# First full version of the DLRM tower kernel: embedding gather, two-layer CIN folded into symmetric pair and triple products, and the top MLP, with hand-placed semaphores

A Trainium2 kernel in raw Bass, reviewed for correctness before it was run.

## The reference

~~~python
import numpy as np
import jax
import jax.numpy as jnp
def _softmax(x, axis=-1):
    return jax.nn.softmax(x, axis=axis)
def _gelu(x):
    return jax.nn.gelu(x, approximate=True)
def _silu(x):
    return jax.nn.silu(x)
def _sigmoid(x):
    return jax.nn.sigmoid(x)
def _layernorm(x, axis=-1, eps=1e-05):
    m = jnp.mean(x, axis=axis, keepdims=True)
    v = jnp.var(x, axis=axis, keepdims=True)
    return (x - m) / jnp.sqrt(v + eps)
def _scatter_add(tgt, idx, src, axis=0):
    return tgt.at[idx].add(src)
def _segment_sum(src, seg, n):
    return jax.ops.segment_sum(src, seg, n)
kernel_name = 'mk_dlrm_tower_d1_rec_r8_059f27'
def setup_inputs(seed: int=0):
    np.random.seed(seed)
    _w = jnp.asarray
    def _rec_inputs():
        import jax
        import jax.numpy as jnp
        _tk = jax.random.key(seed)
        dense_ctx = jax.random.normal(jax.random.fold_in(_tk, 190), (2048, 16), jnp.float32)
        ids = jnp.stack([jax.random.randint(jax.random.fold_in(_tk, 200 + f), (2048,), 0, v, jnp.int32) for f, v in enumerate([12500, 1000, 1250, 1250, 1250, 1000, 12500, 1250, 12500, 1250, 12500, 12500, 12500, 125000, 12500, 125000, 1000, 12500, 125000, 12500, 125000, 1250, 1250, 125000, 1250, 1250])], axis=1)
        tbl_0 = 0.05 * jax.random.normal(jax.random.fold_in(_tk, 500 + 0), (12500, 32), jnp.float32)
        tbl_1 = 0.05 * jax.random.normal(jax.random.fold_in(_tk, 500 + 1), (1000, 32), jnp.float32)
        tbl_2 = 0.05 * jax.random.normal(jax.random.fold_in(_tk, 500 + 2), (1250, 32), jnp.float32)
        tbl_3 = 0.05 * jax.random.normal(jax.random.fold_in(_tk, 500 + 3), (1250, 32), jnp.float32)
        tbl_4 = 0.05 * jax.random.normal(jax.random.fold_in(_tk, 500 + 4), (1250, 32), jnp.float32)
        tbl_5 = 0.05 * jax.random.normal(jax.random.fold_in(_tk, 500 + 5), (1000, 32), jnp.float32)
        tbl_6 = 0.05 * jax.random.normal(jax.random.fold_in(_tk, 500 + 6), (12500, 32), jnp.float32)
        tbl_7 = 0.05 * jax.random.normal(jax.random.fold_in(_tk, 500 + 7), (1250, 32), jnp.float32)
        tbl_8 = 0.05 * jax.random.normal(jax.random.fold_in(_tk, 500 + 8), (12500, 32), jnp.float32)
        tbl_9 = 0.05 * jax.random.normal(jax.random.fold_in(_tk, 500 + 9), (1250, 32), jnp.float32)
        tbl_10 = 0.05 * jax.random.normal(jax.random.fold_in(_tk, 500 + 10), (12500, 32), jnp.float32)
        tbl_11 = 0.05 * jax.random.normal(jax.random.fold_in(_tk, 500 + 11), (12500, 32), jnp.float32)
        tbl_12 = 0.05 * jax.random.normal(jax.random.fold_in(_tk, 500 + 12), (12500, 32), jnp.float32)
        tbl_13 = 0.05 * jax.random.normal(jax.random.fold_in(_tk, 500 + 13), (125000, 32), jnp.float32)
        tbl_14 = 0.05 * jax.random.normal(jax.random.fold_in(_tk, 500 + 14), (12500, 32), jnp.float32)
        tbl_15 = 0.05 * jax.random.normal(jax.random.fold_in(_tk, 500 + 15), (125000, 32), jnp.float32)
        tbl_16 = 0.05 * jax.random.normal(jax.random.fold_in(_tk, 500 + 16), (1000, 32), jnp.float32)
        tbl_17 = 0.05 * jax.random.normal(jax.random.fold_in(_tk, 500 + 17), (12500, 32), jnp.float32)
        tbl_18 = 0.05 * jax.random.normal(jax.random.fold_in(_tk, 500 + 18), (125000, 32), jnp.float32)
        tbl_19 = 0.05 * jax.random.normal(jax.random.fold_in(_tk, 500 + 19), (12500, 32), jnp.float32)
        tbl_20 = 0.05 * jax.random.normal(jax.random.fold_in(_tk, 500 + 20), (125000, 32), jnp.float32)
        tbl_21 = 0.05 * jax.random.normal(jax.random.fold_in(_tk, 500 + 21), (1250, 32), jnp.float32)
        tbl_22 = 0.05 * jax.random.normal(jax.random.fold_in(_tk, 500 + 22), (1250, 32), jnp.float32)
        tbl_23 = 0.05 * jax.random.normal(jax.random.fold_in(_tk, 500 + 23), (125000, 32), jnp.float32)
        tbl_24 = 0.05 * jax.random.normal(jax.random.fold_in(_tk, 500 + 24), (1250, 32), jnp.float32)
        tbl_25 = 0.05 * jax.random.normal(jax.random.fold_in(_tk, 500 + 25), (1250, 32), jnp.float32)
        _rk = jax.random.fold_in(_tk, 7)
        W_top1 = 0.0606339 * jax.random.normal(jax.random.fold_in(_tk, 801), (272, 512), jnp.float32)
        W_top2 = 0.0441942 * jax.random.normal(jax.random.fold_in(_tk, 802), (512, 256), jnp.float32)
        W_top3 = 0.0625 * jax.random.normal(jax.random.fold_in(_tk, 803), (256, 1), jnp.float32)
        b_top1 = jnp.zeros((512,), jnp.float32)
        b_top2 = jnp.zeros((256,), jnp.float32)
        return (dense_ctx, ids, tbl_0, tbl_1, tbl_2, tbl_3, tbl_4, tbl_5, tbl_6, tbl_7, tbl_8, tbl_9, tbl_10, tbl_11, tbl_12, tbl_13, tbl_14, tbl_15, tbl_16, tbl_17, tbl_18, tbl_19, tbl_20, tbl_21, tbl_22, tbl_23, tbl_24, tbl_25, W_top1, b_top1, W_top2, b_top2, W_top3)
    dense_ctx, ids, tbl_0, tbl_1, tbl_2, tbl_3, tbl_4, tbl_5, tbl_6, tbl_7, tbl_8, tbl_9, tbl_10, tbl_11, tbl_12, tbl_13, tbl_14, tbl_15, tbl_16, tbl_17, tbl_18, tbl_19, tbl_20, tbl_21, tbl_22, tbl_23, tbl_24, tbl_25, W_top1, b_top1, W_top2, b_top2, W_top3 = _rec_inputs()
    def _L0_rec_setup():
        import jax, jax.numpy as jnp
        import numpy as np
        M_FIELDS = 26
        H1 = 128
        H2 = 128
        BATCH = 256
        EMB_K = 32
        def _cin_layer(x_prev, x0, W, b):
            return jnp.einsum('bik,bjk,hij->bhk', x_prev, x0, W) + b[None, :, None]
        key = jax.random.key(seed)
        k0, k1, k2, k3, k4 = jax.random.split(key, 5)
        inputs = jax.random.normal(k0, (BATCH, M_FIELDS, EMB_K), dtype=jnp.float32)
        W1 = jax.random.normal(k1, (H1, M_FIELDS, M_FIELDS), dtype=jnp.float32) * 0.05
        b1 = jax.random.normal(k2, (H1,), dtype=jnp.float32) * 0.05
        W2 = jax.random.normal(k3, (H2, H1, M_FIELDS), dtype=jnp.float32) * 0.05
        b2 = jax.random.normal(k4, (H2,), dtype=jnp.float32) * 0.05
        return {'inputs': inputs, 'W1': W1, 'b1': b1, 'W2': W2, 'b2': b2}
    _L0_rec_all = _L0_rec_setup()
    _L0_rec_in = {k: v for k, v in _L0_rec_all.items() if k in ('W1', 'b1', 'W2', 'b2')}
    del _L0_rec_all
    return {'dense_ctx': dense_ctx, 'ids': ids, 'tbl_0': tbl_0, 'tbl_1': tbl_1, 'tbl_2': tbl_2, 'tbl_3': tbl_3, 'tbl_4': tbl_4, 'tbl_5': tbl_5, 'tbl_6': tbl_6, 'tbl_7': tbl_7, 'tbl_8': tbl_8, 'tbl_9': tbl_9, 'tbl_10': tbl_10, 'tbl_11': tbl_11, 'tbl_12': tbl_12, 'tbl_13': tbl_13, 'tbl_14': tbl_14, 'tbl_15': tbl_15, 'tbl_16': tbl_16, 'tbl_17': tbl_17, 'tbl_18': tbl_18, 'tbl_19': tbl_19, 'tbl_20': tbl_20, 'tbl_21': tbl_21, 'tbl_22': tbl_22, 'tbl_23': tbl_23, 'tbl_24': tbl_24, 'tbl_25': tbl_25, 'W_top1': W_top1, 'b_top1': b_top1, 'W_top2': W_top2, 'b_top2': b_top2, 'W_top3': W_top3, 'L0_rec_W1': _L0_rec_in['W1'], 'L0_rec_b1': _L0_rec_in['b1'], 'L0_rec_W2': _L0_rec_in['W2'], 'L0_rec_b2': _L0_rec_in['b2']}
def reference(dense_ctx, ids, tbl_0, tbl_1, tbl_2, tbl_3, tbl_4, tbl_5, tbl_6, tbl_7, tbl_8, tbl_9, tbl_10, tbl_11, tbl_12, tbl_13, tbl_14, tbl_15, tbl_16, tbl_17, tbl_18, tbl_19, tbl_20, tbl_21, tbl_22, tbl_23, tbl_24, tbl_25, W_top1, b_top1, W_top2, b_top2, W_top3, L0_rec_W1, L0_rec_b1, L0_rec_W2, L0_rec_b2):
    import jax
    import jax.numpy as jnp
    def _L0_rec_ref(inputs, W1, b1, W2, b2):
        import jax, jax.numpy as jnp
        import numpy as np
        M_FIELDS = 26
        H1 = 128
        H2 = 128
        BATCH = 256
        EMB_K = 32
        def _cin_layer(x_prev, x0, W, b):
            return jnp.einsum('bik,bjk,hij->bhk', x_prev, x0, W) + b[None, :, None]
        x1 = _cin_layer(inputs, inputs, W1, b1)
        x2 = _cin_layer(x1, inputs, W2, b2)
        res = jnp.concatenate([x1, x2], axis=1)
        return jnp.sum(res, axis=-1)
    e = jnp.stack([tbl_0[ids[:, 0]], tbl_1[ids[:, 1]], tbl_2[ids[:, 2]], tbl_3[ids[:, 3]], tbl_4[ids[:, 4]], tbl_5[ids[:, 5]], tbl_6[ids[:, 6]], tbl_7[ids[:, 7]], tbl_8[ids[:, 8]], tbl_9[ids[:, 9]], tbl_10[ids[:, 10]], tbl_11[ids[:, 11]], tbl_12[ids[:, 12]], tbl_13[ids[:, 13]], tbl_14[ids[:, 14]], tbl_15[ids[:, 15]], tbl_16[ids[:, 16]], tbl_17[ids[:, 17]], tbl_18[ids[:, 18]], tbl_19[ids[:, 19]], tbl_20[ids[:, 20]], tbl_21[ids[:, 21]], tbl_22[ids[:, 22]], tbl_23[ids[:, 23]], tbl_24[ids[:, 24]], tbl_25[ids[:, 25]]], axis=1)
    z = _L0_rec_ref(e, L0_rec_W1, L0_rec_b1, L0_rec_W2, L0_rec_b2)
    z = z.reshape(z.shape[0], -1)
    h = jnp.concatenate([z, dense_ctx], axis=1)
    h = jnp.maximum(h @ W_top1 + b_top1, 0.0)
    h = jnp.maximum(h @ W_top2 + b_top2, 0.0)
    y = h @ W_top3
    return y
_drawn_inputs = setup_inputs
def setup_inputs(seed=0):
    import zlib
    import numpy as np
    out = dict(_drawn_inputs(seed))
    spreads = {'b_top1': (0.0, 2.0), 'b_top2': (0.0, 0.8)}
    factors = {'tbl_0': 8.0,
     'tbl_1': 8.0,
     'tbl_2': 8.0,
     'tbl_3': 8.0,
     'tbl_4': 8.0,
     'tbl_5': 8.0,
     'tbl_6': 8.0,
     'tbl_7': 8.0,
     'tbl_8': 8.0,
     'tbl_9': 8.0,
     'tbl_10': 8.0,
     'tbl_11': 8.0,
     'tbl_12': 8.0,
     'tbl_13': 8.0,
     'tbl_14': 8.0,
     'tbl_15': 8.0,
     'tbl_16': 8.0,
     'tbl_17': 8.0,
     'tbl_18': 8.0,
     'tbl_19': 8.0,
     'tbl_20': 8.0,
     'tbl_21': 8.0,
     'tbl_22': 8.0,
     'tbl_23': 8.0,
     'tbl_24': 8.0,
     'tbl_25': 8.0,
     'L0_rec_W1': 8.0,
     'L0_rec_W2': 4.227,
     'dense_ctx': 6.219}
    for name, (base, spread) in spreads.items():
        noise = np.random.default_rng([zlib.crc32(name.encode()), seed]).standard_normal(out[name].shape)
        drawn = base * np.exp(spread * noise) if base else spread * noise
        out[name] = jnp.asarray(drawn.astype(out[name].dtype))
    for name, factor in factors.items():
        out[name] = (out[name] * factor).astype(out[name].dtype)
    return out
~~~

## The kernel

A first version; none has passed the check yet.

The kernel computes the whole tower in fp32 without forming the CIN layers. W1 and W2 are combined on chip into weights over unordered field triples, and each batch block needs the sums over k of pair and triple products. DVE forms the pair products. TensorE contracts them against a block-diagonal copy of the embeddings, four samples per matmul, and ACT moves the results into `T0` and `T1`. A block of 256 rows then runs through the folded weights and the three MLP layers, with gathers for later tiles overlapping.

~~~python
from contextlib import ExitStack
import concourse.bass as bass
from concourse import mybir
F32 = mybir.dt.float32
I32 = mybir.dt.int32
U32 = mybir.dt.uint32
ALU = mybir.AluOpType
ACT = mybir.ActivationFunctionType
P = 128
F = 26
K = 32
Q4 = P // K
NB = 2048
BLK = 2 * P
BLOCKS = NB // BLK
OCT = 4
H = 128
D1, D2, DC = 512, 256, 16
NA, NX = 13, 5
NY = NA - 2
J0 = NY
def triangle(lo, hi):
    return [(l, l + 1, l, hi) for l in range(lo, hi)]
SEG_A = [(0, NX, NX, NY), (NY, NA, 0, NY), (NY, NY + 1, NY, NA), (NY + 1, NA, NY + 1, NA)]
SEG_XY = triangle(0, NX) + triangle(NX, NY)
SEG_B = triangle(NA, F)
def place(segs, c):
    out = []
    for s in segs:
        out.append((c,) + s)
        c += (s[1] - s[0]) * (s[3] - s[2])
    return out, c
PA, C_XY = place(SEG_A, F)
PXY, C_B = place(SEG_XY, C_XY)
PB, NQ = place(SEG_B, C_B)
R0 = C_B
R1 = NQ - C_XY
N0 = F - J0 + 1
N1 = F + 1
GJ = 9
S_J0, S_U, S_G0, S_J1 = 0, F - J0, F - J0 + 1, F - J0 + 2
S_G1, S_AB = S_J1 + F, S_J1 + F + 1
NS = S_AB + 2
V1W = F * F + 2
def weight_scale(np):
    pair = {}
    for c, l0, l1, m0, m1 in PA + PXY + PB:
        for l in range(l0, l1):
            for m in range(m0, m1):
                pair[c + (l - l0) * (m1 - m0) + m - m0] = (min(l, m), max(l, m))
    w = np.zeros((P, NS), np.float32)
    times = {1: 6, 2: 2, 3: 1}
    for r in range(F, R0):
        l, m = pair[r]
        w[r, S_G0] = 0.5 if l == m else 1.0
        for j in range(max(J0, m), F):
            w[r, S_J0 + j - J0] = 1.0 / times[len({l, m, j})]
    w[:F, S_U] = 1.0
    for r in range(R1):
        l, m = pair[C_XY + r]
        if l >= NA:
            w[r, S_G1] = 0.5 if l == m else 1.0
        for j in range(F):
            own = (j < NA or j >= m) if l >= NA else (j < NY and (j >= m or j < NX <= l))
            if own:
                w[r, S_J1 + j] = 1.0 / times[len({l, m, j})]
    w[:GJ * NA, S_AB] = 1.0
    w[:(F - NA - GJ) * NA, S_AB + 1] = 1.0
    return w
def dlrm_program(nc, ids, tables, dense_t, w1, w2t, b1, b2, wt1, bt1, wt2, bt2, wt3, scale, ident, out):
    with ExitStack() as ctx:
        def sb(name, shape, dt=F32):
            return ctx.enter_context(nc.sbuf_tensor(name + "_sb", shape, dt))
        def sem(name):
            return ctx.enter_context(nc.semaphore(name))
        bank = ctx.enter_context(nc.psum_tensor("bank", [P, 8, 512], F32))
        shared = sb("shared", [P, max(F * V1W, (N0 + N1) * BLK + NS * H)])
        V1 = shared[:, 0:F * V1W].rearrange("p (j x) -> p j x", x=V1W)
        V1p = V1[:, :, 0:F * F].rearrange("p j (l m) -> p j l m", m=F)
        T0 = shared[:, 0:N0 * BLK].rearrange("p (j b) -> p j b", b=BLK)
        T1 = shared[:, N0 * BLK:(N0 + N1) * BLK].rearrange("p (j b) -> p j b", b=BLK)
        V = shared[:, (N0 + N1) * BLK:(N0 + N1) * BLK + NS * H].rearrange("p (s h) -> p s h", h=H)
        Qb = [sb(f"products{u}", [P, max(NQ * K, NS * P)]) for u in range(2)]
        Q = [q[:, 0:NQ * K].rearrange("p (c b) -> p c b", b=K) for q in Qb]
        SP = Qb[1][:, 0:NS * P].rearrange("p (s r) -> p s r", r=P)
        BD = [sb(f"blockdiag{u}", [P, K, Q4, N1]) for u in range(2)]
        E = [sb(f"embedding{u}", [P, F * K]) for u in range(2)]
        idx_all = sb("idx_all", [P, NB // P, F], I32)
        idx = [sb(f"idx{u}", [P, F], I32) for u in range(2)]
        GA = sb("gram_ab", [P, 2, BLK])
        w1_sb = sb("w1", [P, F, F])
        w1s = sb("w1_sym", [P, V1W])
        w2_sb = sb("w2", [P, F, H])
        scale_sb = sb("scale", [P, NS])
        ident_sb = sb("ident", [P, P])
        b_sb = sb("cin_bias", [P, 2])
        bk_sb = sb("cin_bias_k", [P, 2])
        dense_sb = sb("dense", [DC, NB])
        wt1_sb = sb("w_top1", [P, 2, D1])
        wt1d_sb = sb("w_top1_dense", [DC, D1])
        bt1_sb = sb("b_top1", [P, D1 // P])
        wt2_sb = sb("w_top2", [P, D1 // P, D2])
        bt2_sb = sb("b_top2", [P, D2 // P])
        wt3_sb = sb("w_top3", [P, D2 // P])
        z_sb = sb("z", [P, 2, BLK])
        h1_sb = sb("h1", [P, D1 // P, BLK])
        h2_sb = sb("h2", [P, D2 // P, BLK])
        y_sb = sb("y", [1, BLK])
        s_ids = sem("ids_loaded")
        s_wload = sem("cin_weights_loaded")
        s_tload = sem("top_weights_loaded")
        s_zero = sem("zeroed")
        s_w1s = sem("w1_sym_ready")
        s_v1 = sem("v1_products_ready")
        s_v1a = sem("v1_copied_by_act")
        s_v1d = sem("v1_copied_by_dve")
        s_add = sem("weight_sums_step")
        s_vt = sem("weights_transposed")
        s_v = sem("weights_scaled")
        s_bk = sem("cin_bias_ready")
        s_idx = [sem(f"tile_indices_copied{u}") for u in range(2)]
        s_emb = [sem(f"embeddings_gathered{u}") for u in range(2)]
        s_et = [sem(f"embeddings_transposed{u}") for u in range(2)]
        s_q = [sem(f"products_ready{u}") for u in range(2)]
        s_bd = [sem(f"blockdiag_ready{u}") for u in range(2)]
        s_p0 = sem("octet_rows0_ready")
        s_p1 = [sem(f"octet_rows1_ready{u}") for u in range(2)]
        s_e0 = [sem(f"rows0_copied{r}") for r in range(2)]
        s_e1 = [sem(f"rows1_copied{r}") for r in range(2)]
        s_gab = sem("gram_ab_moved")
        s_z = sem("z_ready")
        s_za = sem("z1_copied_by_act")
        s_zd = sem("z2_copied_by_dve")
        s_h1 = sem("h1_ready")
        s_h1a = sem("h1_copied_by_act")
        s_h1d = sem("h1_copied_by_dve")
        s_h2 = sem("h2_ready")
        s_h2a = sem("h2_copied_by_act")
        s_h2d = sem("h2_copied_by_dve")
        s_y = sem("y_ready")
        s_yd = sem("y_copied_by_dve")
        s_out = sem("y_stored")
        GATHERED = 16 * F
        W_LOADS = 16 * 7
        T_LOADS = 16 * 7
        QUADS = -(-NS // 4)
        block = ctx.enter_context(nc.Block())
        @block.sync
        def _(sp):
            sp.dma_start(idx_all[:], ids.rearrange("(t p) f -> p t f", p=P)).then_inc(s_ids, 16)
            for dst, src in ((w1_sb[:], w1), (w2_sb[:], w2t), (scale_sb[:], scale), (ident_sb[:], ident),
                             (w1s[:, F * F:F * F + 1], b1), (b_sb[:, 0:1], b1), (b_sb[:, 1:2], b2)):
                sp.dma_start(dst, src).then_inc(s_wload, 16)
            for dst, src in ((dense_sb[:], dense_t),
                             (wt1_sb[:], wt1[0:2 * H].rearrange("(c p) n -> p c n", p=P)),
                             (wt1d_sb[:], wt1[2 * H:2 * H + DC]),
                             (wt2_sb[:], wt2.rearrange("(c p) n -> p c n", p=P)),
                             (bt1_sb[:], bt1), (bt2_sb[:], bt2), (wt3_sb[:], wt3)):
                sp.dma_start(dst, src).then_inc(s_tload, 16)
            with sp.Fori(0, BLOCKS) as g:
                for r in range(2):
                    sp.wait_ge(s_e0[r], OCT * (g + 1))
                sp.wait_ge(s_z, g)
                for n in range(F - NA):
                    r = n % GJ * NA
                    sp.dma_start(GA[r:r + NA, n // GJ, :], T0[0:NA, NA - J0 + n, :]).then_inc(s_gab, 16)
                sp.wait_ge(s_yd, g + 1)
                sp.dma_start(out.rearrange("(g b) o -> g o b", b=BLK)[g], y_sb[:]).then_inc(s_out, 16)
            sp.wait_ge(s_out, 16 * BLOCKS)
        @block.gpsimd
        def _(pool):
            pool.wait_ge(s_ids, 16)
            with pool.Fori(0, BLOCKS) as g:
                for u in range(2):
                    pool.wait_ge(s_emb[u], GATHERED * g)
                    pool.tensor_copy(idx[u][:], idx_all[:, 2 * g + u, :]).then_inc(s_idx[u], 1)
                    pool.wait_ge(s_idx[u], g + 1)
                    pool.wait_ge(s_et[u], g)
                    pool.nop(nofuse=True)
                    for f in range(F):
                        pool.indirect_dma_start(
                            out=E[u][:, f * K:(f + 1) * K], out_offset=None, in_=tables[f],
                            in_offset=bass.IndirectOffsetOnAxis(ap=idx[u][:, f:f + 1].bitcast(U32), axis=0),
                        ).then_inc(s_emb[u], 16)
        @block.tensor
        def _(pe):
            pe.wait_ge(s_wload, W_LOADS)
            pe.wait_ge(s_w1s, 1)
            half = V1W // 2
            for j in range(F):
                if j >= 4:
                    pe.wait_ge((s_v1a, s_v1d)[j % 2], (j - 4) // 2 + 1)
                b = j % 4 * 2
                for n in range(2):
                    mm = pe.matmul(bank[:, b + n, 0:half], w2_sb[:, j, :], w1s[:, n * half:(n + 1) * half],
                                   start=True, stop=True)
                mm.then_inc(s_v1, 1)
            pe.wait_ge(s_v1a, F // 2)
            pe.wait_ge(s_v1d, F // 2)
            pe.wait_ge(s_add, 4)
            for i in range(QUADS):
                if i >= 8:
                    pe.wait_ge(s_v, i - 7)
                for s in range(4 * i, min(4 * i + 4, NS)):
                    mm = pe.transpose(bank[:, i % 8, s % 4 * H:(s % 4 + 1) * H], SP[:, s, :], ident_sb[:])
                mm.then_inc(s_vt, 1)
            pe.wait_ge(s_v, QUADS)
            pe.wait_ge(s_tload, T_LOADS)
            with pe.Fori(0, BLOCKS) as g:
                for u in range(2):
                    pe.wait_ge(s_q[u], g + 1)
                    pe.wait_ge(s_bd[u], g + 1)
                    for o in range(OCT):
                        r = o % 2
                        pe.wait_ge(s_e0[r], OCT * g + 2 * u + o // 2)
                        for b in range(8):
                            mm = pe.matmul(bank[0:R0, r, b * Q4 * N0:(b + 1) * Q4 * N0],
                                           Q[u][:, 0:R0, 8 * o + b], BD[u][:, 8 * o + b, :, J0:N1],
                                           start=True, stop=True)
                        mm.then_inc(s_p0, 1)
                        pe.wait_ge(s_e1[r], OCT * g + 2 * u + o // 2)
                        for b in range(8):
                            mm = pe.matmul(bank[0:R1, 2 + 2 * r + b // 4, b % 4 * Q4 * N1:(b % 4 + 1) * Q4 * N1],
                                           Q[u][:, C_XY:NQ, 8 * o + b], BD[u][:, 8 * o + b, :, :],
                                           start=True, stop=True)
                        mm.then_inc(s_p1[u], 1)
                for r in range(2):
                    pe.wait_ge(s_e0[r], OCT * (g + 1))
                    pe.wait_ge(s_e1[r], OCT * (g + 1))
                for s in range(N0):
                    pe.matmul(bank[:, 6, 0:BLK], V[0:R0, S_J0 + s, :], T0[0:R0, s, :], start=(s == 0), stop=False)
                for s in range(F):
                    pe.matmul(bank[:, 6, 0:BLK], V[0:R1, S_J1 + s, :], T1[0:R1, s, :], start=False, stop=(s == F - 1))
                pe.matmul(bank[:, 7, 0:BLK], V[0:R0, S_G0, :], T0[0:R0, N0 - 1, :], start=True, stop=False)
                pe.matmul(bank[:, 7, 0:BLK], V[0:R1, S_G1, :], T1[0:R1, N1 - 1, :], start=False, stop=False)
                pe.wait_ge(s_gab, 16 * (F - NA) * (g + 1))
                for c, rows in enumerate((GJ * NA, (F - NA - GJ) * NA)):
                    mm = pe.matmul(bank[:, 7, 0:BLK], V[0:rows, S_AB + c, :], GA[0:rows, c, :],
                                   start=False, stop=(c == 1))
                mm.then_inc(s_z, 1)
                pe.wait_ge(s_za, g + 1)
                pe.wait_ge(s_zd, g + 1)
                for c in range(D1 // P):
                    n = slice(c * P, (c + 1) * P)
                    pe.matmul(bank[:, 2 + c, 0:BLK], wt1d_sb[:, n], dense_sb[:, bass.ds(g * BLK, BLK)],
                              start=True, stop=False)
                    pe.matmul(bank[:, 2 + c, 0:BLK], wt1_sb[:, 0, n], z_sb[:, 0, :], start=False, stop=False)
                    pe.matmul(bank[:, 2 + c, 0:BLK], wt1_sb[:, 1, n], z_sb[:, 1, :],
                              start=False, stop=True).then_inc(s_h1, 1)
                pe.wait_ge(s_h1a, 2 * (g + 1))
                pe.wait_ge(s_h1d, 2 * (g + 1))
                for c in range(D2 // P):
                    for k in range(D1 // P):
                        mm = pe.matmul(bank[:, c, 0:BLK], wt2_sb[:, k, c * P:(c + 1) * P], h1_sb[:, k, :],
                                       start=(k == 0), stop=(k == D1 // P - 1))
                    mm.then_inc(s_h2, 1)
                pe.wait_ge(s_h2a, g + 1)
                pe.wait_ge(s_h2d, g + 1)
                for k in range(D2 // P):
                    mm = pe.matmul(bank[0:1, 6, 0:BLK], wt3_sb[:, k:k + 1], h2_sb[:, k, :],
                                   start=(k == 0), stop=(k == D2 // P - 1))
                mm.then_inc(s_y, 1)
        @block.scalar
        def _(act):
            for j in range(0, F, 2):
                act.wait_ge(s_v1, j + 1)
                b = j % 4 * 2
                act.activation(V1[:, j, :].rearrange("p (n x) -> p n x", n=2), bank[:, b:b + 2, 0:V1W // 2],
                               ACT.Copy).then_inc(s_v1a, 1)
            act.wait_ge(s_zero, 1)
            act.wait_ge(s_add, 4)
            T0o = T0.rearrange("p j (u q o b) -> p u o j q b", u=2, q=Q4, o=OCT)
            T1o = T1.rearrange("p j (u q o k b) -> p u o k j q b", u=2, q=Q4, o=OCT, k=2)
            with act.Fori(0, BLOCKS) as g:
                act.wait_ge(s_z, g)
                for u in range(2):
                    act.wait_ge(s_et[u], g + 1)
                    act.wait_ge(s_p1[u], OCT * g)
                    for q in range(Q4):
                        rows = slice(q * K, (q + 1) * K)
                        ins = act.activation(BD[u][rows, :, q, 0:F],
                                             Q[u][rows, 0:F, :].rearrange("p i b -> p b i"), ACT.Copy)
                    ins.then_inc(s_bd[u], 1)
                    for o in range(OCT):
                        r = o % 2
                        n = 2 * OCT * g + OCT * u + o
                        act.wait_ge(s_p0, n + 1)
                        act.activation(T0o[0:R0, u, o],
                                       bank[0:R0, r, :].rearrange("p (b q j) -> p j q b", b=8, q=Q4),
                                       ACT.Copy).then_inc(s_e0[r], 1)
                        act.wait_ge(s_p1[u], OCT * g + o + 1)
                        for k in range(2):
                            ins = act.activation(
                                T1o[0:R1, u, o, k],
                                bank[0:R1, 2 + 2 * r + k, 0:4 * Q4 * N1].rearrange("p (b q j) -> p j q b", b=4, q=Q4),
                                ACT.Copy)
                        ins.then_inc(s_e1[r], 1)
                act.wait_ge(s_bk, 1)
                act.wait_ge(s_z, g + 1)
                act.activation(z_sb[:, 0, :], bank[:, 7, 0:BLK], ACT.Identity, bias=bk_sb[:, 0:1]).then_inc(s_za, 1)
                for c in (0, 2):
                    act.wait_ge(s_h1, 4 * g + c + 1)
                    act.activation(h1_sb[:, c, :], bank[:, 2 + c, 0:BLK], ACT.Relu,
                                   bias=bt1_sb[:, c:c + 1]).then_inc(s_h1a, 1)
                act.wait_ge(s_h2, 2 * g + 1)
                act.activation(h2_sb[:, 0, :], bank[:, 0, 0:BLK], ACT.Relu,
                               bias=bt2_sb[:, 0:1]).then_inc(s_h2a, 1)
        @block.vector
        def _(dve):
            dve.memset(w1s[:, F * F + 1:V1W], 0.0)
            dve.wait_ge(s_wload, W_LOADS)
            dve.tensor_tensor(w1s[:, 0:F * F].rearrange("p (l m) -> p l m", m=F), w1_sb[:],
                              w1_sb[:].rearrange("p l m -> p m l"), ALU.add).then_inc(s_w1s, 1)
            dve.tensor_scalar(bk_sb[:], b_sb[:], float(K), None, ALU.mult).then_inc(s_bk, 1)
            for u in range(2):
                dve.memset(BD[u][:], 0.0)
            dve.memset(SP, 0.0).then_inc(s_add, 1)
            dve.wait_ge(s_add, 1)
            for u in range(2):
                for q in range(Q4):
                    ins = dve.memset(BD[u][q * K:(q + 1) * K, :, q, F:N1], 1.0)
            ins.then_inc(s_zero, 1)
            for j in range(1, F, 2):
                dve.wait_ge(s_v1, j + 1)
                b = j % 4 * 2
                dve.tensor_copy(V1[:, j, :].rearrange("p (n x) -> p n x", n=2),
                                bank[:, b:b + 2, 0:V1W // 2]).then_inc(s_v1d, 1)
            dve.wait_ge(s_v1a, F // 2)
            dve.wait_ge(s_v1d, F // 2)
            sums = [(S_J0, J0, F, 0, PA + PXY), (S_J1, 0, NY, C_XY, PXY), (S_J1, 0, F, C_XY, PB)]
            def target(s0, j0, j1, c0, seg):
                c, l0, l1, m0, m1 = seg
                n = (l1 - l0) * (m1 - m0)
                return SP[:, s0:s0 + j1 - j0, c - c0:c - c0 + n].rearrange("p j (l m) -> p j l m", l=l1 - l0)
            for s0, j0, j1, c0, segs in sums:
                for seg in segs:
                    c, l0, l1, m0, m1 = seg
                    ins = dve.tensor_tensor(target(s0, j0, j1, c0, seg), V1p[:, j0:j1, l0:l1, m0:m1],
                                            V1p[:, m0:m1, l0:l1, j0:j1].rearrange("p m l j -> p j l m"), ALU.add)
            ins.then_inc(s_add, 1)
            dve.wait_ge(s_add, 2)
            for s0, j0, j1, c0, segs in sums:
                for seg in segs:
                    c, l0, l1, m0, m1 = seg
                    ins = dve.tensor_tensor(target(s0, j0, j1, c0, seg), target(s0, j0, j1, c0, seg),
                                            V1p[:, l0:l1, m0:m1, j0:j1].rearrange("p l m j -> p j l m"), ALU.add)
            ins.then_inc(s_add, 1)
            w1p = w1s[:, 0:F * F].rearrange("p (l m) -> p l m", m=F)
            dve.tensor_copy(SP[:, S_U, 0:F], V1[:, :, F * F])
            for s, c0, segs in ((S_G0, 0, PA + PXY), (S_G1, C_XY, PB)):
                for c, l0, l1, m0, m1 in segs:
                    n = (l1 - l0) * (m1 - m0)
                    dve.tensor_copy(SP[:, s, c - c0:c - c0 + n].rearrange("p (l m) -> p l m", l=l1 - l0),
                                    w1p[:, l0:l1, m0:m1])
            for c, (ja, jb) in enumerate(((NA, NA + GJ), (NA + GJ, F))):
                ins = dve.tensor_copy(SP[:, S_AB + c, 0:(jb - ja) * NA].rearrange("p (j i) -> p j i", i=NA),
                                      w1p[:, ja:jb, 0:NA])
            ins.then_inc(s_add, 1)
            for i in range(QUADS):
                n = min(4, NS - 4 * i)
                dve.wait_ge(s_vt, i + 1)
                dve.tensor_tensor(V[:, 4 * i:4 * i + n, :],
                                  bank[:, i % 8, 0:n * H].rearrange("p (s h) -> p s h", h=H),
                                  scale_sb[:, 4 * i:4 * i + n].unsqueeze(2).broadcast_to([P, n, H]),
                                  ALU.mult).then_inc(s_v, 1)
            with dve.Fori(0, BLOCKS) as g:
                for u in range(2):
                    dve.wait_ge(s_emb[u], GATHERED * (g + 1))
                    dve.wait_ge(s_p1[u], OCT * g)
                    dve.transpose(Q[u][:, 0:F, :].rearrange("p i b -> p (i b)"), E[u][:]).then_inc(s_et[u], 1)
                    dve.wait_ge(s_et[u], g + 1)
                    for c, l0, l1, m0, m1 in PA + PXY + PB:
                        L, M = l1 - l0, m1 - m0
                        ins = dve.tensor_tensor(
                            Q[u][:, c:c + L * M, :].rearrange("p (l m) b -> p l m b", l=L),
                            Q[u][:, l0:l1, :].unsqueeze(2).broadcast_to([P, L, M, K]),
                            Q[u][:, m0:m1, :].unsqueeze(1).broadcast_to([P, L, M, K]), ALU.mult)
                    ins.then_inc(s_q[u], 1)
                dve.wait_ge(s_z, g + 1)
                dve.tensor_scalar(z_sb[:, 1, :], bank[:, 6, 0:BLK], bk_sb[:, 1:2], None, ALU.add).then_inc(s_zd, 1)
                for c in (1, 3):
                    dve.wait_ge(s_h1, 4 * g + c + 1)
                    dve.tensor_scalar(h1_sb[:, c, :], bank[:, 2 + c, 0:BLK], bt1_sb[:, c:c + 1], 0.0,
                                      ALU.add, ALU.max).then_inc(s_h1d, 1)
                dve.wait_ge(s_h2, 2 * g + 2)
                dve.tensor_scalar(h2_sb[:, 1, :], bank[:, 1, 0:BLK], bt2_sb[:, 1:2], 0.0,
                                  ALU.add, ALU.max).then_inc(s_h2d, 1)
                dve.wait_ge(s_y, g + 1)
                dve.wait_ge(s_out, 16 * g)
                dve.tensor_copy(y_sb[:], bank[0:1, 6, 0:BLK]).then_inc(s_yd, 1)
def kernel(**inputs):
    import numpy as np
    import concourse.bacc as bacc
    from concourse import mybir
    from concourse.bass_utils import run_bass_kernel_spmd as run
    nc = bacc.Bacc("TRN2", target_bir_lowering=False, num_devices=1)
    arrays = {}
    def given(name, a):
        arrays[name] = np.ascontiguousarray(a)
        return nc.dram_tensor(name, arrays[name].shape, mybir.dt.from_np(arrays[name].dtype),
                              kind="ExternalInput").ap()
    args = [
        given("ids", inputs["ids"]),
        [given(f"tbl_{f}", inputs[f"tbl_{f}"]) for f in range(F)],
        given("dense_t", np.asarray(inputs["dense_ctx"]).T),
        given("w1", inputs["L0_rec_W1"]),
        given("w2t", np.asarray(inputs["L0_rec_W2"]).transpose(1, 2, 0)),
        given("b1", np.asarray(inputs["L0_rec_b1"]).reshape(H, 1)),
        given("b2", np.asarray(inputs["L0_rec_b2"]).reshape(H, 1)),
        given("w_top1_in", inputs["W_top1"]),
        given("b_top1_in", np.asarray(inputs["b_top1"]).reshape(D1 // P, P).T),
        given("w_top2_in", inputs["W_top2"]),
        given("b_top2_in", np.asarray(inputs["b_top2"]).reshape(D2 // P, P).T),
        given("w_top3_in", np.asarray(inputs["W_top3"]).reshape(D2 // P, P).T),
        given("weight_scale", weight_scale(np)),
        given("identity", np.eye(P, dtype=np.float32)),
    ]
    out = nc.dram_tensor("y_out", (NB, 1), F32, kind="ExternalOutput").ap()
    dlrm_program(nc, *args, out)
    return run(nc, [arrays], core_ids=[0]).results[0]["y_out"]
~~~

## The check

The check is the build for the chip, then a run in the instruction-level simulator with its race detector on. The run must end, and the outputs must be finite and agree with the reference within bounds. The ways it can end:

A. it passes
B. a data race: two accesses to the same memory (SBUF, PSUM or DRAM) that nothing orders, a PSUM bank conflict among them
C. a semaphore race: a wait that different increments can meet, or an increment or clear that is not ordered with a wait and can change what the wait sees
D. deadlock or hang: instructions wait on each other for ever, whether the build finds the cycle, the simulator stops, or the run times out
E. NaN or inf turns up in an output or on the way
F. wrong values: finite, but they differ from the reference by more than the check allows
G. a read of memory that was never written or still holds another tile's data, or an access out of bounds
H. the build refuses the kernel: no space, an operand or instruction that the hardware rules do not allow, or a check of the builder such as low-precision accumulation
I. the chip stops the program with an error

## The review, before the run

**Constants.** R0=117, R1=127, N0=16, N1=27, NS=46, NQ=208, QUADS=12.

**SBUF space.** The tensors sum to about 209,100 bytes per partition. The largest are `shared` 70,512, `products` 53,248, `blockdiag` 27,648 and `w2` 13,312. The Trainium skill's SBUF page gives about 208 KiB (212,992) usable, so it fits with under 4 KB spare.

**PSUM banks.**
- V1 phase: `b = j % 4 * 2`. ACT drains banks 0-1 and 4-5, DVE drains 2-3 and 6-7. PE returns to a pair only after `(j - 4) // 2 + 1` drains. Safe.
- Transposes: bank `i % 8`, reused after `s_v >= i - 7`. The loop starts after `s_v >= QUADS`. Safe.
- Octets: rows0 fill 8·64=512 columns of bank r. Rows1 fill 4·108=432 columns of banks 2 to 5. The wait `OCT * g + 2 * u + o // 2` equals the earlier drains of that r. Safe.
- z uses banks 6 and 7, h1 uses 2 to 5, h2 uses 0 and 1; each group is drained behind a PE wait.
- y sits in bank 6 and PE never waits on `s_yd`. DVE's y copy precedes its next `s_q` increments, which PE awaits before the next z. Ordered.
- Several `start=True` matmuls share a bank, but none of those groups accumulates. As the skill's PSUM page says, a start clears bits, not data.

**Aliased SBUF.**
- `T0`, `T1` and `V` lie over `V1`. ACT waits `s_add >= 4`, after DVE's last V1 read. DVE writes V only after `s_vt`, which follows the same point.
- `SP` lies in `Qb[1]`. DVE first writes Q[1] after all twelve `s_vt` waits.

**Same-engine read-after-write on DVE.** The transpose is followed by `dve.wait_ge(s_et[u], g + 1)`. The memsets are followed by `s_add >= 1`, and the first sum pass by `s_add >= 2`. `bk_sb` and `w1s` are covered by those waits too.

**Loop buffers.**
- Q and BD are rewritten after `s_p1[u] >= OCT * g`, and PE had waited on `s_bd` and `s_q`.
- E is refilled after `s_et[u] >= g`, and idx after `GATHERED * g`.
- T0 and T1 are rewritten after `s_z >= g`. That increment follows PE's wait on `s_gab`, so the GA copies have finished reading T0.
- GA is rewritten after `s_z >= g`. `y_sb` is guarded by `s_out`.
- The top biases reach ACT and DVE through PE's `s_tload` wait.

**Counts.** Both load lists have 7 DMAs, matching 112. Gathers are 26·16 per tile, GA moves 13·16 per block. `s_e0[r]` and `s_e1[r]` gain 4 per block. Compute semaphores have a single incrementing engine, and DMA waits use the total of a batch that nothing overlaps. No cycle: DVE reaches its `s_z` wait having issued both tiles, and of the same block's counts SP needs only `s_e0` to release GA.

**Algebra.** V1[j][l,m]+V1[m][l,j]+V1[l][m,j] holds all six permutations, and `times` divides by 6, 2 or 1.
- Triples with two or three fields at 13 or above fall to B pairs.
- Those with one such field, or with maximum 11 or 12, fall to T0.
- XXX, XXY, XYY and YYY fall to T1 through `j >= m or j < NX <= l`.

Each is covered exactly once. z1 is split over S_G0, S_G1 and S_AB, and the GA row order `n % GJ * NA + i` matches SP. The b1 term comes through column 676 and S_U. Biases are multiplied by 32.

**Layout and initialisation.** The 32×32 block transpose gives Q[(q,k), f, b]. Columns u·128+q·32+o·8+b match the batch order. SP and BD are fully memset, w1s column 677 is zeroed, and only written rows are read. DVE and ACT patterns have at most three free dimensions. Arithmetic is fp32 throughout.

**Least trusted.** The operand acceptance of the octet matmuls comes first: a flat `[117, 64]` output against a `[128, 4, 16]` moving operand. The narrow SBUF margin comes next. The element counts agree, and no line breaks a known rule.

Chances: A 0.64, B 0.08, C 0.04, D 0.03, E 0.01, F 0.05, G 0.03, H 0.11, I 0.01

Forecast: A.

## The result

The version passed the check.

## Why

The build, the end of the run and the comparison all came out well, so the layout questions the review left open are settled. The build took a flat `[117, 64]` output against a `[128, 4, 16]` moving operand, and about 209,100 bytes per partition fitted. No run leaves a part out, so every "would break" below is read from the code and not run.

**Octet banks.** PE fills bank `r` for every second octet, and ACT drains it. `pe.wait_ge(s_e0[r], OCT * g + 2 * u + o // 2)` counts exactly the earlier drains of that `r`. In block 0 the targets for r=0 are 0, 1, 2, 3, and block 1 begins at 4. `s_e1` runs the same way for banks 2 to 5.
- One less, and PE could write a bank ACT still reads.
- One more, and PE, whose wait stands before the octet's matmuls, would wait for ACT's drain of that same octet. ACT stands at `act.wait_ge(s_p0, n + 1)` for those matmuls, so both would stop.

**Bank 6 and the result row.** PE never waits on `s_yd`. The y copy is the last DVE instruction of a trip, and the products that raise `s_q` in the next trip follow it. PE passes `pe.wait_ge(s_q[u], g + 1)` before its next z matmuls. Deferring the y copy behind both tiles' products of the next trip would leave bank 6 unordered.

**Transpose then products.** `dve.wait_ge(s_et[u], g + 1)` stands between two DVE instructions. The Trainium skill's VectorE page reports that a same-engine read after a write can be stale without a wait, so leaving the line out would be a fault, not a saving.

**Gathers.** Pool can run ahead of the other engines and has its own guards. `pool.wait_ge(s_emb[u], GATHERED * g)` keeps `idx[u]` until the earlier gathers have finished. `pool.wait_ge(s_et[u], g)` keeps `E[u]` until DVE has transposed it.

**Moved rows.** SP waits on both `s_e0` totals before it copies `T0` into `GA`. PE waits for all 13 copies of the block through `s_gab` before it reads `GA` and raises `s_z`. A smaller target could pass with some copies still landing.

**Spare guards.** Several loop-head waits repeat an order that already exists. ACT and DVE pass `s_z >= g + 1` inside every trip, after all octets of that block. So `act.wait_ge(s_z, g)` and the `s_p1[u] >= OCT * g` waits add nothing while the trip keeps this shape. ACT's `s_z` wait and DVE's `s_p1` wait would start to matter if the z and MLP part were moved to overlap the next block. ACT's `s_p1` wait would still repeat its own wait for the last octet of the block before.

**Aliases.** `SP` lies in `Qb[1]`. DVE first writes `Q[1]` after its `s_vt` loop, so PE has read all of `SP`. `T0`, `T1` and `V` lie over `V1`. The first write to them follows `s_add` reaching 4, which comes after DVE's last read of `V1`.

**Numbers.** Pairs with both fields below 13 number 55 + 36 = 91, and `SEG_B` gives another 91. With the ownership rules in `weight_scale`, each unordered triple is taken once. `times` removes the repeats among the six permutations.

What is not settled is how far the outputs lie from the reference within the bounds, and how much SBUF the build really had left.

## On a chip

No chip run is shown. The pass leaves open the rounding of fp32 matmuls on the chip and the behaviour under real timing of orders that hold only through another engine, such as the bank 6 path. This rests on the code and on nothing measured.

## The review in hindsight

The forecast was right. One step that carried weight was following bank 6 although PE has no wait on `s_yd`: the review found the path through "DVE's y copy precedes its next `s_q` increments, which PE awaits before the next z". Stopping at the missing wait would have suggested a race. The coverage count of triples closed the main risk of wrong values.

Its two least trusted places, the flat output of the octet matmuls and the small SBUF margin, were fairly chosen, since it is the build that accepts or refuses them.

There is one real gap. Numerics got only "Arithmetic is fp32 throughout". The folding adds three V1 terms and reorders long sums against scaled-up inputs, yet no magnitude was estimated. The review also credits `s_z >= g` and `s_p1[u] >= OCT * g` with orders that ACT's and DVE's own earlier waits on `s_z` already give. The conclusion stands, but a reader would not learn which waits carry the load.

## What to carry to other kernels

When a reused bank or buffer has no wait of its own, look for a path through another engine's program order before calling it a race. Check that the increment on the path comes from an instruction that cannot finish before the access in question, and write the path down, because moving one instruction can remove it. For alternating buffers that each have their own release semaphore, put the first few trips' real counts into the wait expression and see that each equals the earlier releases, no more and no fewer. When algebra is folded into index tables, count the pairs or triples by class and show that each is owned once.
